# A change to a kernel

A Trainium2 kernel in raw Bass. Each change is traced through the code before it is run; then its result is given, and at the end why.

## The inputs

From the reference program:

~~~python
kernel_name = 'mk_dlrm_tower_d1_rec_r8_5e5980'
~~~

The reference program's inputs, by name, type and shape:

~~~text
r_dense_features: float32 [2048, 128]
ids: int32 [2048, 26]
tbl_0: float32 [1000, 128]
tbl_1: float32 [1250, 128]
tbl_2: float32 [12500, 128]
tbl_3: float32 [125000, 128]
tbl_4: float32 [1000, 128]
tbl_5: float32 [1000, 128]
tbl_6: float32 [12500, 128]
tbl_7: float32 [1250, 128]
tbl_8: float32 [1000, 128]
tbl_9: float32 [12500, 128]
tbl_10: float32 [12500, 128]
tbl_11: float32 [12500, 128]
tbl_12: float32 [1250, 128]
tbl_13: float32 [1000, 128]
tbl_14: float32 [12500, 128]
tbl_15: float32 [1250, 128]
tbl_16: float32 [12500, 128]
tbl_17: float32 [1000, 128]
tbl_18: float32 [12500, 128]
tbl_19: float32 [1250, 128]
tbl_20: float32 [1250, 128]
tbl_21: float32 [1250, 128]
tbl_22: float32 [1250, 128]
tbl_23: float32 [1000, 128]
tbl_24: float32 [1250, 128]
tbl_25: float32 [1000, 128]
W_top1: float32 [607, 512]
b_top1: float32 [512]
W_top2: float32 [512, 256]
b_top2: float32 [256]
W_top3: float32 [256, 1]
~~~

## The kernel

This version passes the check below. Parts that the changes do not touch are left out, as marked.

~~~python
from contextlib import ExitStack
import concourse.bass as bass
from concourse import mybir
P = 128
ALU = mybir.AluOpType
ACT = mybir.ActivationFunctionType
F32 = mybir.dt.float32
I32 = mybir.dt.int32
U32 = mybir.dt.uint32
# ... lines 10 to 17 stand in the diff
    H1, H2 = w1.shape[1], w2.shape[1]
    M1, M2 = H1 // P, H2 // P
    PAIRS = N * (N - 1) // 2
    R = 2 * P
    ROUNDS = B // R
    assert D == P and B % (2 * R) == 0 and w1.shape[0] == 2 * D + PAIRS and N == VECTORS
    PASSES = ROUNDS // 2
# ... lines 25 to 35 left out
    NP = 32
    PAIR = 2 * N
    SLOT = 64
    assert QS * SLOT == 2 * 512 and PAIR <= SLOT
    NR = N - len(SPREAD)
    groups = [list(range(a, min(a + 4, NR))) for a in range(0, NR, 4)]
    NG = len(groups)
    X = len(SPREAD)
    V = tables[SPREAD[0] - 1].shape[0]
    KP = 125
    KH = 4
    KT = [tables[f - 1].shape[0] // KP for f in SPREAD]
    T0 = [sum(KT[:n]) for n in range(X + 1)]
# ... lines 49 to 54 stand in the diff
    NB = 3
    LOADS = X // NB
    assert X == 9 and NG == 5 and H % RING == 0 and X % NB == 0 and LOADS % 2 == 1
    with ExitStack() as ctx:
        def sb(name, shape, dt=F32):
            return ctx.enter_context(nc.sbuf_tensor(name, shape, dt))
        def ps(name, shape):
            return ctx.enter_context(nc.psum_tensor(name, shape, F32))
        def sem(name):
            return ctx.enter_context(nc.semaphore(name))
        ident = sb("ident", [P, P])
        idx_sb = sb("idx_sb", [P, 4, NR - 1], I32)
        idx = [idx_sb[:, v] for v in range(4)]
        rows = [sb(f"rows{u}", [P, NR, D]) for u in range(2)]
        vecs = [sb(f"vecs{s}", [P, 2, P, NP]) for s in range(2)]
        inter = sb("inter", [P, JG, P])
        x_hi = sb("x_hi", [P, JG + 1, R], F32R)
        x_lo = sb("x_lo", [P, JG + 1, R], F32R)
# ... lines 73 to 75 left out
        small = sb("small", [P, M1 + 2 * M2])
        b1_sb, b2_sb, w3_sb = small[:, 0:M1], small[:, M1:M1 + M2], small[:, M1 + M2:]
        h1_sb = sb("h1_sb", [P, M1, R])
        h2_sb = h1_sb[:, 0:M2, :]
        w_dense1, w_dense2 = [w2_sb[:, m * (M1 // 2):(m + 1) * (M1 // 2), :].rearrange("p m n -> p (m n)") for m in range(2)]
        assert (M1 // 2) * H2 == H1
        ids_sb = [sb(f"ids_sb{n}", [P, NB, R], I32) for n in range(2)]
        ids_first = w2_sb[:, 0:NB, :].bitcast(I32)
        assert H2 == R and LOADS == 3
        y_wide = sb("y_wide", [P, 2 * R])
        y_sb = y_wide[0:1].rearrange("p (r n) -> p r n", r=2)
        unread = y_wide[64:P, 0:448]
        row_of_i = [inter[:, n, 0:kt].bitcast(I32) for n, kt in enumerate((LONG, SHORT))]
# ... lines 89 to 94 stand in the diff
        W_PIECES = ((0, 2), (4, 5), (2, 4))
        FIRST_W, DENSE_W, LAST_W = range(X, X + 3)
        PIECES = [*range(X), FIRST_W, DENSE_W, LAST_W]
        N_PIECES = X + len(W_PIECES)
# ... lines 99 to 111 stand in the diff
            if n == DENSE_W:
                return w_dense1
            return h1_sb[:].rearrange("p m r -> p (m r)")
        late_ps = ps("late_ps", [P, 2, 512])
        row_ps = late_ps[:, 0]
        row_of = {LONG: row_ps[:, 0:LONG], SHORT: row_ps[:, LONG:LONG + SHORT]}
        turn_ps = [late_ps[:, 1], *(ps(f"turn_ps{k}", [P, 512])[:] for k in range(2))]
        dots_ps = ps("dots_ps", [P, QS, SLOT])
        last_dots_ps = late_ps[:].rearrange("p k (s c) -> p (k s) c", c=SLOT)
        mlp_ps = [ps(f"mlp_ps{m}", [P, 512])[:, 0:R] for m in range(2)]
# ... lines 122 to 128 stand in the diff
        rows_cast = sem("rows_cast")
        ids_in = [sem(f"ids_in{n}") for n in range(2)]
        ids_first_in = sem("ids_first_in")
# ... lines 132 to 137 stand in the diff
        dense_w_in = sem("dense_w_in")
        mlp_w_in = sem("mlp_w_in")
        dense_w_sum = sem("dense_w_sum")
# ... lines 141 to 144 left out
        gathered = [[sem(f"gathered{u}_{k}") for k in range(NG)] for u in range(2)]
        tiles_begun = sem("tiles_begun")
        pauses_begun = sem("pauses_begun")
        pauses_made = sem("pauses_made")
# ... lines 149 to 151 left out
        compared = sem("compared")
        onehot_used = sem("onehot_used")
        fetched = sem("fetched")
# ... lines 155 to 167 left out
        def groups_of(tiles):
            return (tiles + 2) * NG
        def static(i):
            return isinstance(i, int)
        def items_made(i, r, k=0):
            return i * (2 * X) + (r + 1) * X + k
        def halves_made(i, r, k=0):
            return i * (2 * H) + (r + 1) * H + H0[k]
        def part_buffer(k, h):
            return onehot[(H0[k] + h) % RING]
        def ids_place(r, k):
            return (r + 1 + k // NB) % 2
        def ids_count(i, r, k):
            before = (r + 1) * LOADS + k // NB
            return i * (LOADS * 16) + (before // 2 + 1 - (before > LOADS - 1 and before % 2 == 0)) * 16
        turns = []
        for k in range(X):
            turns.append(("item", 0, k))
            if k in FIRST_TURNS:
                turns.append(("rows", 0, FIRST_TURNS.index(k)))
        for n in range(ROUNDS - 1):
            if n:
                turns += [("rows", 2 * n, 0), ("rows", 2 * n, 1), ("item", n + 1, 0)]
                turns += [("rows", 2 * n, k) for k in range(2, NG)]
                turns += [("item", n + 1, 1), ("item", n + 1, 2), *(("rows", 2 * n + 1, k) for k in range(NG))]
            else:
# ... lines 194 to 202 stand in the diff
            kind, a, k = turns[n]
            if kind == "item":
# ... lines 205 to 216 stand in the diff
                step((i, 1), (i, 0))
                step((i + 1, 0), (i, 1))
            last_step(PASSES - 1)
        block = ctx.enter_context(nc.Block())
        @block.sync
        def _(sp):
            def load_idx(i, v):
                sp.dma_start(idx[v][:], ids[bass.ds(i * (4 * P) + v * P, P), :]).then_inc(idx_in[v], 16)
            def load_dense(i, v):
                u = v % 2
                sp.dma_start(rows[u][:, 0, :], dense[bass.ds(i * (4 * P) + v * P, P), :]).then_inc(dense_in[u], 16)
            def load_table(n):
                src = tables[SPREAD[n] - 1].rearrange("(p t) d -> p (t d)", t=KT[n])
                for a, b in ((0, 112), (112, KP)):
                    sp.dma_start(staged_piece(n)[a:b], src[a:b]).then_inc(staged[n], 16)
            def load_ids(i, r, n, place=None):
                r, n = r + n // LOADS, n % LOADS
                if not (static(i) and i == 0 and r == -1):
                    done = (r * LOADS + n + LOADS - 2) // LOADS - 1
                    last = (n - 2) % LOADS * NB + NB
                    sp.wait_ge(compared, halves_made(i, done) + H0[last])
                if place is None:
                    place, filled = ids_sb[ids_place(r, n * NB)], ids_in[ids_place(r, n * NB)]
                else:
                    filled = ids_first_in
                src = ids_by_round[bass.ds(i * 2 + r + 1, 1), n * NB * R:(n + 1) * NB * R]
                sp.dma_start(place[0:KP].rearrange("p k n -> p (k n)"), src.to_broadcast([KP, NB * R])).then_inc(filled, 16)
            load_idx(0, 0)
            load_ids(0, -1, 0)
            load_table(0)
            load_table(1)
            load_ids(0, -1, 1)
            load_ids(0, -1, 2, ids_first)
# ... lines 250 to 255 left out
            for n in range(8, X):
                sp.wait_ge(lo_made, split_count((n - 8) * 2 + 1))
                load_table(n)
            sp.dma_start(staged_piece(FIRST_W), w1_laid[:, 0:2 * H1]).then_inc(staged[FIRST_W], 16)
# ... lines 260 to 262 left out
            load_ids(0, -1, 3)
            sp.wait_ge(compared, H)
            sp.dma_start(staged_piece(DENSE_W), w1_laid[:, 4 * H1:5 * H1]).then_inc(staged[DENSE_W], 16)
            sp.dma_start(w_dense2, w1[D + PAIRS:2 * D + PAIRS, :]).then_inc(dense_w_in, 16)
            sp.dma_start(small[:], small_laid[:, :]).then_inc(mlp_w_in, 16)
            load_ids(0, -1, 4)
            def load_last_w1():
                sp.wait_ge(lo_made, split_count(FIRST_W))
                sp.dma_start(staged_piece(LAST_W), w1_laid[:, 2 * H1:4 * H1]).then_inc(staged[LAST_W], 16)
# ... lines 272 to 277 stand in the diff
                load_idx(i + 1, v)
            def write_y(i, r):
                sp.wait_ge(y_kept, i * 2 + r + 1)
                sp.dma_start(out[bass.ds((i * 2 + r) * R, R), :].rearrange("t o -> o t"), y_sb[:, r, :]).then_inc(
# ... lines 282 to 296 stand in the diff
                write_y(i, 0)
# ... lines 298 to 308 stand in the diff
        def _(pool):
            PAUSES = NR - 1
            def pause(i, v, n):
# ... lines 312 to 318 stand in the diff
                pool.wait_ge(idx_in[v], i * 16 + 16)
                pool.wait_ge(transposed, i * (4 * NG) + groups_of(v - 1))
# ... lines 321 to 327 stand in the diff
                                in_offset=bass.IndirectOffsetOnAxis(ap=idx[v][:, s - 1:s].bitcast(U32), axis=0),
                            ).then_inc(gathered[v % 2][k], 16)
                            pause(i, v, s - 1)
            for n, kt in enumerate((LONG, SHORT)):
                pool.iota(row_of_i[n], pattern=[[1, kt]], base=0, channel_multiplier=kt).then_inc(rows_counted, 1)
            pool.iota(mask_i, pattern=[[-1, JG]], base=0, channel_multiplier=1).then_inc(mask_begun, 1)
            pool.memset(ident[:], 1.0).then_inc(ident_set, 1)
            pool.wait_ge(ident_set, 1)
            pool.affine_select(out=ident[:], in_=ident[:], compare_op=ALU.is_equal, fill=0.0, base=0,
# ... lines 337 to 353 stand in the diff
                        pe.wait_ge(*taken(turn_of["rows", i * 4 + v, k] - 3))
                    bank = bank_of("rows", i * 4 + v, k)
                    for n, s in enumerate(group):
                        last = pe.transpose(bank[:, n * P:(n + 1) * P], rows[u][:, s, :], ident[:])
                    last.then_inc(transposed, 1)
            def dots(i, v, u, place=dots_ps):
                vs = vecs[v // 2][:, v % 2]
                first = static(i) and i == 0 and v == 0
                if u == 0:
                    end = (i * 4 + v + 1) * NG
# ... lines 364 to 374 stand in the diff
                for h in range(2):
                    for n in range(QS):
                        b = u * UNITS * 2 * QS + h * 2 * QS + n * 2
                        last = pe.matmul(place[h * 64:h * 64 + 64, n, 0:PAIR],
                                         vs[:, b:b + 2, :].rearrange("p b f -> p (b f)"), vs[:, b:b + 2, 0:N],
                                         start=True, stop=True)
                    last.then_inc(dots_done, 1)
            def fetch(i, r, k):
                before = halves_made(i, r, k)
                turn = turn_of["item", i * 2 + r + 1, k]
                bank = turn_ps[turn % 3][:, 0:R]
                for h, (a, n) in enumerate(PARTS[k]):
                    pe.wait_ge(compared, before + h + 1)
                    if h == 0 and turn >= 3:
                        pe.wait_ge(*taken(turn - 3))
                    for t in range(a, a + n):
                        for part in (t_hi, t_lo):
# ... lines 392 to 397 stand in the diff
                for m in ms:
                    if m == 0:
                        pe.wait_ge(lo_made, N_PIECES)
                        pe.wait_ge(x_hi_made, parts)
                        if not (static(i) and i == 0 and r == 0):
# ... lines 403 to 405 left out
                    for at in range(3 * (JG + 1)):
# ... lines 407 to 412 left out
                        last = pe.matmul(mlp_ps[m % 2], w[:, jj, m * P:(m + 1) * P], x[:, jj, :],
                                         start=(at == 0), stop=(at == 3 * (JG + 1) - 1))
                    last.then_inc(h1_done, 1)
            def layer2(i, r, m):
                if m == 0:
                    pe.wait_ge(mlp_w_in, 32)
                    pe.wait_ge(relu1_done, i * (2 * M1) + (r + 1) * M1)
                for k in range(M1):
# ... lines 421 to 427 stand in the diff
                                     start=(k == 0), stop=(k == M2 - 1))
                last.then_inc(y_done, 1)
            def end_of_layers(i):
                parts, before = i * 8 + 8, i * (2 * M1) + M1
                pe.wait_ge(x_hi_made, parts - 1)
                pe.wait_ge(x_lo_made, parts - 1)
                pe.wait_ge(inter_by_act, i * (4 * NA) + 3 * NA + PER_UNIT)
                pe.wait_ge(inter_by_dve, i * (4 * ND) + 3 * ND + PER_UNIT)
# ... lines 436 to 443 stand in the diff
                        else:
                            jj, w, x = at - 2 * JG, w_hi, x_lo
                        if m == 0 and at == 0:
# ... lines 447 to 449 left out
                        last = pe.matmul(end_ps[m], w[:, jj, m * P:(m + 1) * P], x[:, jj, :],
                                         start=False, stop=(at == 3 * JG - 1))
                    last.then_inc(h1_done, 1)
                pe.wait_ge(y_kept, i * 2 + 1)
                for ks in (range(M1 - 1), (M1 - 1,)):
                    for m in range(M2):
                        for k in ks:
                            pe.wait_ge(relu1_done, before + k + 1)
                            last = pe.matmul(mlp_ps[m], w2_sb[:, k, m * P:(m + 1) * P], h1_sb[:, k, :],
                                             start=(k == 0), stop=(k == M1 - 1))
                        if M1 - 1 in ks:
                            last.then_inc(h2_done, 1)
                for k in range(M2):
                    pe.wait_ge(relu2_done, i * (2 * M2) + M2 + k + 1)
                    last = pe.matmul(end_ps[0][0:1], w3_sb[:, k:k + 1], end_h2_sb[:, k, :],
                                     start=(k == 0), stop=(k == M2 - 1))
                last.then_inc(y_done, 1)
            def stay_busy(bank, n):
                for _ in range(n):
                    pe.transpose(bank[:, 0:P], ident[:], ident[:])
            pe.sem_inc(transposed, groups_of(0))
            def step(now, prev):
                i, r = now
                v = r * 2
                if prev:
                    transpose_rows(i, v, (0, 1))
                    fetch(i, r, 0)
                    transpose_rows(i, v, (2, 3, 4))
                    layer1(*prev, 0)
                else:
                    for k in range(X):
                        pe.wait_ge(lo_made, split_count(k))
                        fetch(0, -1, k)
                        if k == 1:
                            pe.wait_ge(ident_made, 1)
                        if k in FIRST_TURNS:
                            transpose_rows(i, v, (FIRST_TURNS.index(k),))
                dots(i, v, 0)
                if not prev:
                    fetch(i, r, 0)
                fetch(i, r, 1)
                if prev:
                    layer1(*prev, 1)
                else:
                    transpose_rows(i, v + 1, (0, 1))
                fetch(i, r, 2)
                dots(i, v, 1)
                if prev:
                    transpose_rows(i, v + 1, (0, 1))
                    layer1(*prev, 2)
                    layer1(*prev, 3)
                transpose_rows(i, v + 1, (2, 3, 4))
                fetch(i, r, 3)
                dots(i, v + 1, 0)
                fetch(i, r, 4)
                if prev:
                    layer2(*prev, 0)
                fetch(i, r, 5)
                dots(i, v + 1, 1)
                fetch(i, r, 6)
                if prev:
                    layer2(*prev, 1)
                fetch(i, r, 7)
                if prev:
                    layer3(*prev)
# ... lines 515 to 520 stand in the diff
                dots(i, 2, 1)
                transpose_rows(i, 3, (0, 1))
# ... lines 523 to 540 stand in the diff
        def products_of(q, a, n, place=dots_ps):
            o = q % 2 * N
            return place[q * 32:q * 32 + N, :, o + a:o + a + n].rearrange("p s j -> p j s")
# ... lines 544 to 548 left out
        def _(act):
            def copy_fetched(i, r, *ks):
                for k in ks:
                    act.wait_ge(onehot_used, halves_made(i, r, k) + len(PARTS[k]))
# ... lines 553 to 559 stand in the diff
            def take_vectors(i, v, *ks):
                for k in ks:
                    assert ((i * 4 + v) * NG + k) % 2 == 0
                    copy_vecs(act, nc.scalar.copy, i, v, k, vecs_by_act)
            def zero_pads(s):
                nc.scalar.copy(vecs[s][:, :, :, N:], inter[:, 0:2, :].rearrange("p t (b o) -> p t b o", o=1).to_broadcast(
                    [P, 2, P, NP - N])).then_inc(pads_zero, 1)
            def take_products(i, v, u, place=dots_ps):
                if u == 0 and not (static(i) and i == 0 and v == 0):
                    act.wait_ge(x_lo_made, i * 8 + v * 2)
                for q in range(Q):
                    act.wait_ge(dots_done, i * (8 * UNITS) + v * 2 * UNITS + u * 2 + q // 2 + 1)
                    for g in range(Q):
                        nc.scalar.copy(inter_of(u, q, g, 0, count[g]),
                                       products_of(q, g * JG, count[g], place)).then_inc(inter_by_act, 1)
            def split_dense(i, v):
                mine = slice((v % 2) * P, (v % 2 + 1) * P)
                nc.scalar.copy(x_hi[:, JG, mine].rearrange("p (h two s) -> p h two s", two=2, s=QS),
                               in_turn(vecs[v // 2][:, v % 2, :, 0])).then_inc(x_hi_made, 1)
            def split_input(i, v, dense_too=True):
                mine = slice((v % 2) * P, (v % 2 + 1) * P)
                if dense_too:
                    split_dense(i, v)
                act.wait_ge(inter_by_act, i * (4 * NA) + (v + 1) * NA)
                act.wait_ge(inter_by_dve, i * (4 * ND) + (v + 1) * ND)
                nc.scalar.copy(x_hi[:, 0:JG, mine], inter[:]).then_inc(x_hi_made, 1)
            def rectify1(i, r, *ms):
                for m in ms:
                    if m == 0:
                        act.wait_ge(mlp_w_in, 32)
# ... lines 590 to 596 stand in the diff
                                         bias=b2_sb[:, m:m + 1]).then_inc(relu2_done, 1)
            def step(now, prev):
                i, r = now
# ... lines 600 to 605 left out
                else:
                    for n in range(3):
                        split(n)
                    act.wait_ge(pads_zero, 1)
                    zero_pads(0)
                    for n in range(X):
                        copy_fetched(0, -1, n)
                        if n + 3 < X:
                            split(n + 3)
                        if n in FIRST_TURNS[::2]:
                            take_vectors(i, v, FIRST_TURNS.index(n))
                    act.wait_ge(lo_made, split_count(X - 1))
# ... lines 618 to 625 left out
                else:
                    split(FIRST_W)
                    take_vectors(i, v + 1, 1)
                copy_fetched(i, r, 2)
                take_products(i, v, 1)
                if prev:
                    take_vectors(i, v + 1, 1)
# ... lines 633 to 638 stand in the diff
                take_products(i, v + 1, 0)
                copy_fetched(i, r, 4, 5)
                take_products(i, v + 1, 1)
                copy_fetched(i, r, 6)
                if prev:
                    rectify2(*prev, 0, 1)
                else:
                    split(LAST_W)
                split_input(i, v + 1)
# ... lines 648 to 653 stand in the diff
                take_products(i, 2, 1)
                take_vectors(i, 3, 1)
                rectify1(i, 0, 3)
                split_input(i, 2)
# ... lines 658 to 667 stand in the diff
                for m in range(M2):
                    act.wait_ge(h2_done, i * (2 * M2) + M2 + m + 1)
                    nc.scalar.activation(end_h2_sb[:, m, :], mlp_ps[m], ACT.Relu,
                                         bias=b2_sb[:, m:m + 1]).then_inc(relu2_done, 1)
            written_out(step, last_step)
        @block.vector
        def _(dve):
            def compare(i, r, k, first=0, last=None):
                r, k = r + k // X, k % X
                before = halves_made(i, r, k)
                for h, (a, n) in list(enumerate(PARTS[k]))[first:last]:
                    home = ids_sb[ids_place(r, k)][0:KP, k % NB, :]
                    if r < 0 and k >= (LOADS - 1) * NB:
                        home = ids_first[0:KP, k % NB, :]
                        if h == 0:
                            dve.wait_ge(ids_first_in, 16)
                    elif h == 0:
                        dve.wait_ge(ids_in[ids_place(r, k)], ids_count(i, r, k))
                    if not (static(before) and before + h < RING):
                        dve.wait_ge(onehot_used, before + h - RING + 1)
                    dve.tensor_tensor(
# ... lines 689 to 694 stand in the diff
                dve.tensor_copy(row_of[kt], row_of_i[n]).then_inc(rows_cast, 1)
            dve.wait_ge(rows_cast, 2)
            def split(n):
                dve.wait_ge(hi_made, split_count(n))
                dve.tensor_tensor(piece(n, False), staged_piece(n), piece(n, True).bitcast(F32),
                                  ALU.subtract).then_inc(lo_made, 1)
# ... lines 701 to 714 left out
            def sum_dense_weights():
                dve.wait_ge(dense_w_in, 16)
                dve.wait_ge(staged[DENSE_W], 16)
                dense_part = staged_piece(DENSE_W)
                dve.tensor_tensor(dense_part, dense_part, w_dense2, ALU.add).then_inc(dense_w_sum, 1)
            def take_vectors(i, v, *ks):
                for k in ks:
                    assert ((i * 4 + v) * NG + k) % 2 == 1
                    copy_vecs(dve, dve.tensor_copy, i, v, k, vecs_by_dve)
            def merge_products(i, v, u, place=dots_ps):
                for q in range(Q):
                    dve.wait_ge(inter_by_act, i * (4 * NA) + v * NA + u * PER_UNIT + (q + 1) * Q)
                    dve.sem_inc(quadrants_begun, 1)
                    for g, (c, n) in enumerate(merged):
                        a = c - g * JG
                        dve.copy_predicated(
                            inter_of(u, q, g, a, n),
                            mask[g * 32:g * 32 + N, a:a + n].rearrange("p (j s) -> p j s", s=1).to_broadcast([N, n, QS]),
                            products_of(q, c + SECOND, n, place)).then_inc(inter_by_dve, 1)
            def split_dense(i, v):
# ... lines 735 to 737 left out
                dve.tensor_tensor(turned[1], in_turn(vecs[v // 2][:, v % 2, :, 0]), turned[0].bitcast(F32),
                                  ALU.subtract).then_inc(x_lo_made, 1)
            def split_input(i, v, dense_too=True):
                mine = slice((v % 2) * P, (v % 2 + 1) * P)
                if dense_too:
                    split_dense(i, v)
                dve.wait_ge(x_hi_made, i * 8 + v * 2 + 2)
                dve.tensor_tensor(x_lo[:, 0:JG, mine], inter[:], x_hi[:, 0:JG, mine].bitcast(F32),
                                  ALU.subtract).then_inc(x_lo_made, 1)
            def keep_y(i, r, bank=mlp_ps[0]):
# ... lines 748 to 750 left out
                dve.tensor_copy(in_turn(y_sb[:, r, :]),
                                bank[0:1].rearrange("p (h two s) -> p h two s", two=2, s=QS)).then_inc(y_kept, 1)
            def step(now, prev):
                i, r = now
                v = r * 2
                if prev:
                    take_vectors(i, v, 1, 3)
                    compare(i, r, 1)
                    compare(i, r, 2)
                else:
                    compare(0, -1, 0)
                    compare(0, -1, 1)
                    make_mask()
                    split(0)
                    for k in range(1, X):
                        split(k)
                        if k + 1 < X:
                            compare(0, -1, k + 1)
# ... lines 769 to 771 left out
                    compare(i, r, 0)
                    compare(i, r, 1)
                merge_products(i, v, 0)
                if not prev:
                    compare(i, r, 2)
                    take_vectors(i, v + 1, 0)
                    split(FIRST_W)
                compare(i, r, 3)
# ... lines 780 to 782 left out
                if prev:
                    take_vectors(i, v + 1, 0)
                else:
# ... lines 786 to 791 stand in the diff
                merge_products(i, v + 1, 0)
                compare(i, r, 6)
                compare(i, r, 7)
                merge_products(i, v + 1, 1)
                compare(i, r, 8)
# ... lines 797 to 803 stand in the diff
                take_vectors(i, 2, 1, 3)
                merge_products(i, 2, 0)
                merge_products(i, 2, 1)
                take_vectors(i, 3, 0, 2)
                split_input(i, 2)
                split_dense(i, 3)
                take_vectors(i, 3, 4)
                merge_products(i, 3, 0)
                merge_products(i, 3, 1, last_dots_ps)
                keep_y(i, 0)
                split_input(i, 3, False)
                keep_y(i, 1, end_ps[0])
            written_out(step, last_step)
TABLES = [f"tbl_{f}" for f in range(26)]
INPUTS = ["r_dense_features", "ids", *TABLES, "W_top1", "b_top1", "W_top2", "b_top2", "W_top3"]
def columns_of_pairs():
    pairs = {}
# ... lines 821 to 826 left out
    assert len({frozenset(p) for p in ((i, j) for (i, _), j in pairs.items())}) == len(pairs) == 351
    return pairs
def lay_out_w1(w1):
    import numpy as np
    n, d = VECTORS, 128
    laid = np.zeros((128, 5, w1.shape[1]), w1.dtype)
    for (i, c), j in columns_of_pairs().items():
        g, jj = divmod(c, 4)
        a, b = sorted((ORDER[i], ORDER[j]))
        laid[32 * g + i, jj] = w1[d + a * n - a * (a + 1) // 2 + b - a - 1]
    laid[:, 4] = w1[:d]
    return laid.reshape(128, -1)
def kernel(**inputs):
    import numpy as np
    import concourse.bacc as bacc
    from concourse.bass_utils import run_bass_kernel_spmd
    nc = bacc.Bacc("TRN2", target_bir_lowering=False, num_devices=1, dynamic_dma_scratch_size=2048)
    given = {name: np.ascontiguousarray(inputs[name]) for name in INPUTS}
    given["W_top1_laid"] = lay_out_w1(given["W_top1"])
# ... lines 846 to 852 stand in the diff
    for name, a in given.items():
        arrays[f"in_{name}"] = a
# ... lines 855 to 861 stand in the diff
~~~

## The check

Each version is built for the chip and then run in the instruction-level simulator with its race detector on. The run must end, and the outputs must be finite and agree with the reference within bounds. A version can fail by a data race, a semaphore race, a deadlock, NaN or inf, wrong values, a read of memory that it has not written, or a refusal by the build. The simulator fills memory that was never written with NaN and refuses most reads of bytes that still belong to an earlier tile. The race detector takes semaphore waits and drains, with what follows from them, as order. Queue order serves between TensorE's matmuls and transposes, except in the row-tile case below; on another engine it does not order a compute instruction's write after an earlier compute instruction's read, whatever the distance. It also counts as data races, when nothing orders them, two engines on one PSUM bank and 32-partition quadrant, reads included; two matmuls from different row tiles of one tiling mode into one bank and quadrant; and two Pool instructions in which different Q7 cores both read or both write the same 16 partitions, the cores being counted from each operand's start partition. A wait on an engine's compute instruction covers its earlier compute instructions. Most reads of SBUF or PSUM bytes last written under another tensor's name are refused, padding included.

## Change 1, to the kernel above

~~~diff
--- before.py
+++ after.py
@@ -10,8 +10,9 @@
 F32R = mybir.dt.float32r
 VECTORS = 27
 SPREAD = (1, 5, 6, 9, 14, 18, 24, 26, 2)
+ADDED = 25
 ORDER = [f for f in range(VECTORS) if f not in SPREAD] + list(SPREAD)
-def dlrm_tower(nc, dense, ids, ids_by_round, tables, w1, w1_laid, w2, small_laid, out):
+def dlrm_tower(nc, dense, ids, ids_by_round, ids_added, tables, w1, w1_laid, w2, small_laid, out):
     B, D = dense.shape
     F = len(tables)
     N = F + 1
@@ -49,6 +50,9 @@
     LONG, SHORT = max(KT), min(KT)
     assert all(tables[f - 1].shape[0] == KP * KT[n] for n, f in enumerate(SPREAD))
     PARTS = [{8: ((0, 4), (4, 4)), 10: ((0, 3), (3, 3), (6, 2), (8, 2))}[kt] for kt in KT]
+    assert ORDER[NR - 1] == ADDED and tables[ADDED - 1].shape[0] == KP * LONG
+    ADDED_PARTS = PARTS[KT.index(LONG)]
+    LAST_TILES = (2 * ROUNDS - 2, 2 * ROUNDS - 1)
     H0 = [sum(len(p) for p in PARTS[:n]) for n in range(X + 1)]
     H = H0[X]
     RING = 4
@@ -89,6 +93,8 @@
         mask_i = inter[:, 2, 0:JG].bitcast(I32)
         mask_f = inter[:, 3, 0:JG]
         t_hi = sb("t_hi", [P, T0[X], D], F32R)
+        with nc.sbuf_tensor("t_added", [P, LONG * D], F32) as t_added:
+            pass
         t_lo = sb("t_lo", [P, T0[X], D], F32R)
         mask = sb("mask", [P, JG], I32)
         onehot = [sb(f"onehot{n}", [P, KH, R], F32R) for n in range(RING)]
@@ -99,13 +105,17 @@
         SIZE = SHORT * D
         assert 8 * SIZE <= 2 * P * NP and SIZE == 2 * H1 == M1 * R and sorted(PIECES) == list(range(N_PIECES))
         def split_count(n):
-            return PIECES.index(n) + 1
+            return PIECES.index(n) + 1 if n < N_PIECES else n + 1
         def piece(n, hi):
+            if n == N_PIECES:
+                return (t_hi if hi else t_lo)[0:KP, 0:LONG].rearrange("p t d -> p (t d)")
             if n < X:
                 return (t_hi if hi else t_lo)[0:KP, T0[n]:T0[n + 1]].rearrange("p t d -> p (t d)")
             a, b = W_PIECES[n - X]
             return (w_hi if hi else w_lo)[:, a:b, :].rearrange("p j n -> p (j n)")
         def staged_piece(n):
+            if n == N_PIECES:
+                return t_added[0:KP]
             if n < X:
                 at = (n if n < 8 else (n - 8) * 2) * SIZE
                 return vecs[1][:].rearrange("p t b n -> p (t b n)")[0:KP, at:at + KT[n] * D]
@@ -122,7 +132,8 @@
         flat_dots_ps = dots_ps[:].rearrange("p s c -> p (s c)")
         end_ps = [turn_ps[1][:, 0:R], turn_ps[2][:, 0:R], flat_dots_ps[:, 0:R], flat_dots_ps[:, 512:512 + R]]
         assert M1 == len(end_ps)
-        end_h2_sb = rows[0][:, 0:M2 * R // D, :].rearrange("p s d -> p (s d)").rearrange("p (m r) -> p m r", r=R)
+        first_h2_sb, end_h2_sb = [rows[0][:, a:a + M2 * R // D, :].rearrange("p s d -> p (s d)").rearrange("p (m r) -> p m r", r=R)
+                                  for a in (M2 * R // D, 0)]
         ident_set = sem("ident_set")
         ident_made = sem("ident_made")
         rows_counted = sem("rows_counted")
@@ -132,6 +143,8 @@
         mask_begun = sem("mask_begun")
         mask_steps = sem("mask_steps")
         staged = [sem(f"staged{n}") for n in range(N_PIECES)]
+        added_in = sem("added_in")
+        ids_added_in = sem("ids_added_in")
         hi_made = sem("hi_made")
         lo_made = sem("lo_made")
         pads_zero = sem("pads_zero")
@@ -194,9 +207,11 @@
                 turns += [("item", 1, 0), ("item", 1, 1), ("rows", 1, 0), ("rows", 1, 1), ("item", 1, 2)]
                 turns += [("rows", 1, k) for k in range(2, NG)]
             turns += [("item", n + 1, k) for k in range(3, X)]
-        turns += [("rows", 2 * ROUNDS - 2, k) for k in range(NG)] + [("rows", 2 * ROUNDS - 1, k) for k in range(NG)]
+        turns += [("rows", 2 * ROUNDS - 2, k) for k in range(NG)] + [("item", ROUNDS - 1, X)] + [("rows", 2 * ROUNDS - 1, k) for k in range(NG)]
         turn_of = {turn: n for n, turn in enumerate(turns)}
-        assert len(turn_of) == len(turns) == ROUNDS * (X + 2 * NG)
+        assert len(turn_of) == len(turns) == ROUNDS * (X + 2 * NG) + 1
+        def gathered_of(tile, k):
+            return [s for s in groups[k] if tile not in LAST_TILES or ORDER[s] != ADDED]
         def bank_of(*turn):
             return turn_ps[turn_of[turn] % 3]
         def taken(n):
@@ -205,12 +220,6 @@
                 return fetched, a * X + k + 1
             kk = a * NG + k
             return (vecs_by_dve if kk % 2 else vecs_by_act), kk // 2 + 1
-        def passes(eng, step, last_step):
-            step((0, 0), None)
-            with eng.Fori(0, PASSES - 1) as i:
-                step((i, 1), (i, 0))
-                step((i + 1, 0), (i, 1))
-            last_step(PASSES - 1)
         def written_out(step, last_step):
             step((0, 0), None)
             for i in range(PASSES - 1):
@@ -272,6 +281,14 @@
             def load_w2():
                 sp.wait_ge(lo_made, split_count(DENSE_W))
                 sp.dma_start(w2_sb[:], w2.rearrange("(m p) n -> p m n", p=P)).then_inc(mlp_w_in, 16)
+            def load_added(i):
+                sp.wait_ge(onehot_used, halves_made(i, 0, 2))
+                src = tables[ADDED - 1].rearrange("(p t) d -> p (t d)", t=LONG)
+                for a, b in ((0, 112), (112, KP)):
+                    sp.dma_start(t_added[a:b], src[a:b]).then_inc(added_in, 16)
+            def load_ids_added(i):
+                sp.wait_ge(compared, halves_made(i, 0) + H0[2 * NB])
+                sp.dma_start(ids_sb[ids_place(1, 0)][0:KP, 0, :], ids_added[:, :].to_broadcast([KP, R])).then_inc(ids_added_in, 16)
             def refill(i, v):
                 sp.wait_ge(transposed, i * (4 * NG) + groups_of(v + 1))
                 load_dense(*((i, v + 2) if v < 2 else (i + 1, v - 2)))
@@ -282,15 +299,21 @@
                     out_written[r], 16)
             def step(now, prev):
                 i, r = now
+                last = now == (PASSES - 1, 0)
                 load_ids(i, r, 2)
                 refill(i, r * 2)
-                load_ids(i, r, 3)
+                if last:
+                    load_added(i)
+                    load_ids_added(i)
+                else:
+                    load_ids(i, r, 3)
                 if not prev:
                     load_last_w1()
                 refill(i, r * 2 + 1)
                 if not prev:
                     load_w2()
-                load_ids(i, r, 4)
+                if not last:
+                    load_ids(i, r, 4)
                 if prev:
                     write_y(*prev)
             def last_step(i):
@@ -298,11 +321,9 @@
                 write_y(i, 1)
             for r in range(2):
                 sp.sem_inc(out_written[r], 16)
-            passes(sp, step, last_step)
+            written_out(step, last_step)
             for r in range(2):
                 sp.wait_ge(out_written[r], 16 + 16 * PASSES)
-            for n in range(LOADS - 1):
-                sp.wait_ge(ids_in[ids_place(1, n * NB)], ids_count(PASSES - 1, 1, n * NB))
             for v in range(2):
                 sp.wait_ge(idx_in[v], 16 * (PASSES + 1))
         @block.gpsimd
@@ -312,7 +333,7 @@
                 if static(i) and i == 0 and v == 0 and n == 0:
                     pool.wait_ge(ident_made, 1)
                 else:
-                    pool.wait_ge(pauses_made, i * (4 * PAUSES) + v * PAUSES + n)
+                    pool.wait_ge(pauses_made, i * (4 * PAUSES) + v * PAUSES + n - (static(i) and i * 4 + v == LAST_TILES[1]))
                 pool.sem_inc(pauses_begun, 1)
                 pool.memset(unread, 0.0).then_inc(pauses_made, 1)
             def gather_tile(i, v):
@@ -321,7 +342,7 @@
                 pool.sem_inc(tiles_begun, 1)
                 for k, group in enumerate(groups):
                     for s in group:
-                        if ORDER[s]:
+                        if ORDER[s] and not (static(i) and s not in gathered_of(i * 4 + v, k)):
                             f = ORDER[s]
                             nc.gpsimd.indirect_dma_start(
                                 out=rows[v % 2][:, s, :], out_offset=None, in_=tables[f - 1][:, :],
@@ -337,17 +358,20 @@
                                pattern=[[-1, P]], channel_multiplier=1).then_inc(ident_made, 1)
             for v in range(4):
                 gather_tile(0, v)
-            with pool.Fori(0, PASSES - 1) as i:
+            with pool.Fori(0, PASSES - 2) as i:
                 for v in range(4):
                     gather_tile(i + 1, v)
+            for v in range(4):
+                gather_tile(PASSES - 1, v)
         @block.tensor
         def _(pe):
             def transpose_rows(i, v, ks):
                 u = v % 2
                 for k in ks:
-                    group = groups[k]
-                    n_gathers = len([s for s in group if ORDER[s]])
-                    pe.wait_ge(gathered[u][k], i * (32 * n_gathers) + (v // 2 + 1) * 16 * n_gathers)
+                    n_gathers = len([s for s in groups[k] if ORDER[s]])
+                    group = gathered_of(i * 4 + v, k)
+                    pe.wait_ge(gathered[u][k], i * (32 * n_gathers) + (v // 2 + 1) * 16 * n_gathers
+                               - 16 * (len(groups[k]) - len(group)))
                     if k == 0:
                         pe.wait_ge(dense_in[u], i * 32 + (v // 2 + 1) * 16)
                     if turn_of["rows", i * 4 + v, k] >= 3:
@@ -364,11 +388,11 @@
                     pe.wait_ge(vecs_by_act, (end + 1) // 2)
                     pe.wait_ge(vecs_by_dve, end // 2)
                     if v % 2 == 0:
-                        pe.wait_ge(fetched, items_made(i, v // 2))
+                        pe.wait_ge(fetched, items_made(i, v // 2) + (i * 4 + v in LAST_TILES))
                     if first:
                         pe.wait_ge(pads_zero, 2)
                 if place is last_dots_ps:
-                    pe.wait_ge(fetched, items_made(i, v // 2))
+                    pe.wait_ge(fetched, items_made(i, v // 2) + 1)
                 elif not (first and u == 0):
                     pe.wait_ge(inter_by_act, i * (4 * NA) + v * NA + u * PER_UNIT)
                     pe.wait_ge(inter_by_dve, i * (4 * ND) + v * ND + u * PER_UNIT)
@@ -392,6 +416,21 @@
                             last = pe.matmul(bank, part[0:KP, T0[k] + t, :], part_buffer(k, h)[0:KP, t - a, :],
                                              start=(t == 0 and part is t_hi),
                                              stop=(t == KT[k] - 1 and part is t_lo))
+                    last.then_inc(onehot_used, 1)
+            def fetch_added(i):
+                before = halves_made(i, 1)
+                turn = turn_of["item", ROUNDS - 1, X]
+                bank = turn_ps[turn % 3][:, 0:R]
+                pe.wait_ge(lo_made, split_count(N_PIECES))
+                for h, (a, n) in enumerate(ADDED_PARTS):
+                    pe.wait_ge(compared, before + h + 1)
+                    if h == 0:
+                        pe.wait_ge(*taken(turn - 3))
+                    for t in range(a, a + n):
+                        for part in (t_hi, t_lo):
+                            last = pe.matmul(bank, part[0:KP, t, :], onehot[(before + h) % RING][0:KP, t - a, :],
+                                             start=(t == 0 and part is t_hi),
+                                             stop=(t == LONG - 1 and part is t_lo))
                     last.then_inc(onehot_used, 1)
             def layer1(i, r, *ms):
                 parts = i * 8 + (r + 1) * 4
@@ -421,7 +460,7 @@
                     last = pe.matmul(mlp_ps[m], w2_sb[:, k, m * P:(m + 1) * P], h1_sb[:, k, :],
                                      start=(k == 0), stop=(k == M1 - 1))
                 last.then_inc(h2_done, 1)
-            def layer3(i, r):
+            def layer3(i, r, h2_sb=h2_sb):
                 pe.wait_ge(relu2_done, i * (2 * M2) + (r + 1) * M2)
                 for k in range(M2):
                     last = pe.matmul(mlp_ps[0][0:1], w3_sb[:, k:k + 1], h2_sb[:, k, :],
@@ -436,8 +475,10 @@
                 for m in range(M1):
                     for n, (w, x) in enumerate(((w_hi, x_hi), (w_lo, x_hi), (w_hi, x_lo))):
                         pe.matmul(end_ps[m], w[:, JG, m * P:(m + 1) * P], x[:, JG, :], start=(n == 0), stop=False)
-                stay_busy(mlp_ps[1], 14)
+                layer2(i, 0, 1)
                 for m in range(M1):
+                    if m == 1:
+                        layer3(i, 0, first_h2_sb)
                     for at in range(3 * JG):
                         if at < 2 * JG:
                             jj, w, x = at // 2, (w_hi, w_lo)[at % 2], x_hi
@@ -515,6 +556,7 @@
                 fetch(i, r, 8)
             def last_step(i):
                 transpose_rows(i, 2, range(NG))
+                fetch_added(i)
                 layer1(i, 0, 0)
                 dots(i, 2, 0)
                 layer1(i, 0, 1, 2)
@@ -523,18 +565,16 @@
                 layer1(i, 0, 3)
                 transpose_rows(i, 3, (2,))
                 layer2(i, 0, 0)
-                stay_busy(row_ps, 32)
+                stay_busy(row_ps, 6)
                 transpose_rows(i, 3, (3,))
-                layer2(i, 0, 1)
                 stay_busy(row_ps, 4)
                 transpose_rows(i, 3, (4,))
                 dots(i, 3, 0)
                 dots(i, 3, 1, last_dots_ps)
-                layer3(i, 0)
                 end_of_layers(i)
             written_out(step, last_step)
         def copy_vecs(eng, copy, i, v, k, done):
-            a, n = groups[k][0], len(groups[k])
+            a, n = groups[k][0], len(gathered_of(i * 4 + v, k))
             eng.wait_ge(transposed, groups_of(i * 4 + v) + k + 1)
             copy(vecs[v // 2][:, v % 2, :, a:a + n],
                  bank_of("rows", i * 4 + v, k)[:, 0:n * P].rearrange("p (f b) -> p b f", f=n)).then_inc(done, 1)
@@ -553,7 +593,10 @@
                     nc.scalar.copy(vecs[(r + 1) % 2][:, :, :, NR + k],
                                    bank_of("item", i * 2 + r + 1, k)[:, 0:R].rearrange("p (t b) -> p t b", t=2)).then_inc(fetched, 1)
             def split(n):
-                act.wait_ge(staged[n], 32 if n < X else 16)
+                if n == N_PIECES:
+                    act.wait_ge(added_in, 32)
+                else:
+                    act.wait_ge(staged[n], 32 if n < X else 16)
                 if n == DENSE_W:
                     act.wait_ge(dense_w_sum, 1)
                 nc.scalar.copy(piece(n, True), staged_piece(n)).then_inc(hi_made, 1)
@@ -590,7 +633,11 @@
                     act.wait_ge(h1_done, i * (2 * M1) + r * M1 + m + 1)
                     nc.scalar.activation(h1_sb[:, m, :], mlp_ps[m % 2], ACT.Relu,
                                          bias=b1_sb[:, m:m + 1]).then_inc(relu1_done, 1)
-            def rectify2(i, r, *ms):
+            def copy_added(i):
+                act.wait_ge(onehot_used, halves_made(i, 1) + len(ADDED_PARTS))
+                nc.scalar.copy(vecs[1][:, :, :, NR - 1],
+                               bank_of("item", ROUNDS - 1, X)[:, 0:R].rearrange("p (t b) -> p t b", t=2)).then_inc(fetched, 1)
+            def rectify2(i, r, *ms, h2_sb=h2_sb):
                 for m in ms:
                     act.wait_ge(h2_done, i * (2 * M2) + r * M2 + M2)
                     nc.scalar.activation(h2_sb[:, m, :], mlp_ps[m], ACT.Relu,
@@ -633,6 +680,8 @@
                     rectify1(*prev, 2, 3)
                 else:
                     split(DENSE_W)
+                if now == (PASSES - 1, 0):
+                    split(N_PIECES)
                 split_input(i, v)
                 take_vectors(i, v + 1, 3)
                 copy_fetched(i, r, 3)
@@ -648,6 +697,7 @@
                 copy_fetched(i, r, 7, 8)
             def last_step(i):
                 take_vectors(i, 2, 0, 2, 4)
+                copy_added(i)
                 rectify1(i, 0, 0)
                 take_products(i, 2, 0)
                 rectify1(i, 0, 1, 2)
@@ -658,10 +708,10 @@
                 act.wait_ge(*taken(turn_of["rows", i * 4 + 3, 0]))
                 split_dense(i, 3)
                 take_vectors(i, 3, 3)
-                rectify2(i, 0, 0, 1)
                 take_products(i, 3, 0)
                 take_products(i, 3, 1, last_dots_ps)
                 split_input(i, 3, False)
+                rectify2(i, 0, 0, 1, h2_sb=first_h2_sb)
                 for m in range(M1):
                     act.wait_ge(h1_done, i * (2 * M1) + M1 + m + 1)
                     nc.scalar.activation(h1_sb[:, m, :], end_ps[m], ACT.Relu, bias=b1_sb[:, m:m + 1]).then_inc(relu1_done, 1)
@@ -689,6 +739,16 @@
                         part_buffer(k, h)[0:KP, 0:n],
                         home.rearrange("p (o r) -> p o r", o=1).to_broadcast([KP, n, R]),
                         row_of[KT[k]][0:KP, a:a + n].rearrange("p (t o) -> p t o", o=1).to_broadcast([KP, n, R]),
+                        ALU.is_equal).then_inc(compared, 1)
+            def compare_added(i):
+                before = halves_made(i, 1)
+                dve.wait_ge(ids_added_in, 16)
+                for h, (a, n) in enumerate(ADDED_PARTS):
+                    dve.wait_ge(onehot_used, before + h - RING + 1)
+                    dve.tensor_tensor(
+                        onehot[(before + h) % RING][0:KP, 0:n],
+                        ids_sb[ids_place(1, 0)][0:KP, 0:1, :].to_broadcast([KP, n, R]),
+                        row_of[LONG][0:KP, a:a + n].rearrange("p (t o) -> p t o", o=1).to_broadcast([KP, n, R]),
                         ALU.is_equal).then_inc(compared, 1)
             dve.wait_ge(rows_counted, 2)
             for n, kt in enumerate((LONG, SHORT)):
@@ -786,6 +846,8 @@
                     split(DENSE_W)
                 take_vectors(i, v + 1, 2)
                 split_input(i, v)
+                if now == (PASSES - 1, 0):
+                    split(N_PIECES)
                 take_vectors(i, v + 1, 4)
                 compare(i, r, 4)
                 compare(i, r, 5)
@@ -797,7 +859,10 @@
                 split_input(i, v + 1)
                 if not prev:
                     split(LAST_W)
-                compare(i, r, 9)
+                if now == (PASSES - 1, 0):
+                    compare_added(i)
+                else:
+                    compare(i, r, 9)
                 if prev:
                     keep_y(*prev)
             def last_step(i):
@@ -846,7 +911,8 @@
     given["small_laid"] = np.concatenate([given[name].reshape(-1, 128).T for name in ("b_top1", "b_top2", "W_top3")], axis=1)
     ids = given["ids"]
     given["ids"] = np.concatenate([ids, ids[:256]])[:, [f - 1 for f in ORDER[1:VECTORS - len(SPREAD)]]]
-    by_item = np.concatenate([ids, ids[:256]])[:, [f - 1 for f in SPREAD]]
+    by_item = ids[:, [f - 1 for f in SPREAD]]
+    given["ids_added"] = ids[-256:, ADDED - 1].reshape(1, 256)
     given["ids_by_round"] = by_item.reshape(-1, 256, len(SPREAD)).transpose(0, 2, 1).reshape(-1, len(SPREAD) * 256)
     given = {name: np.ascontiguousarray(a) for name, a in given.items()}
     arrays, aps = {}, {}
@@ -855,7 +921,7 @@
         aps[name] = nc.dram_tensor(f"in_{name}", a.shape, mybir.dt.from_np(a.dtype), kind="ExternalInput").ap()
     batch = aps["r_dense_features"].shape[0]
     out = nc.dram_tensor("out", (batch, 1), F32, kind="ExternalOutput").ap()
-    dlrm_tower(nc, aps["r_dense_features"], aps["ids"], aps["ids_by_round"], [aps[t] for t in TABLES], aps["W_top1"],
+    dlrm_tower(nc, aps["r_dense_features"], aps["ids"], aps["ids_by_round"], aps["ids_added"], [aps[t] for t in TABLES], aps["W_top1"],
                aps["W_top1_laid"], aps["W_top2"], aps["small_laid"], out)
     r = run_bass_kernel_spmd(nc, [arrays], core_ids=[0])
     return r.results[0]["out"]
~~~

### Trace

1. The hunks in order.
- Signature: `ADDED = 25` and a new argument `ids_added`.
- Constants: `ADDED_PARTS`, `LAST_TILES`.
- SBUF: `t_added` is opened and closed just before `t_lo`, so they share an address.
- `split_count`, `piece`, `staged_piece`: a case `n == N_PIECES`.
- `first_h2_sb`, `end_h2_sb`: two parts of `rows[0]`.
- Semaphores `added_in`, `ids_added_in`.
- `turns`: one more item turn. `gathered_of` drops field 25 in the last two tiles.
- SP: `load_added`, `load_ids_added`, two `load_ids` calls dropped on the last step, `written_out` in place of `passes`, end waits on `ids_in` removed.
- Pool: one gather fewer in each of the last two tiles, pause counts less one, last pass static.
- PE: gather counts, `fetched` counts, `fetch_added`; `layer2(i, 0, 1)` and `layer3` moved into `end_of_layers`.
- ACT: `split(N_PIECES)`, `copy_added`, `rectify2` moved after `split_input(i, 3, False)`.
- DVE: `compare_added`, `split(N_PIECES)`; its `last_step` is not touched.
- Host: `ids_added` made, `by_item` no longer padded.

2. Field selection. `ORDER` keeps 18 unspread fields, 0 to 25 without eight of the spread ones; 26 is spread, so `ORDER[17]` is 25. With NR = 18 the groups are four of four and `[16, 17]`. For the last tiles group 4 becomes `[16]`. `copy_vecs` then takes n = 1, writing column 16, and column 17 comes from `copy_added`. Both tiles of the last round lie in `vecs[1]`, which `copy_added` writes. Column coverage is complete.

3. Does `t_added` overwrite live `t_lo`? `load_added` waits `onehot_used >= halves_made(i, 0, 2)`, the count after the last matmul of `fetch(i, 0, 1)`. Items 0 and 1 hold at least 16 tiles, and `t_added` covers LONG = 10. Later fetches of this step start at T0[2]. ACT reads `t_added` after `added_in` 32 and writes `t_hi[.., 0:10]`. DVE waits `hi_made >= 13` (12 pieces plus this one), reads `t_added` and writes `t_lo` over the same elements in place. PE waits `lo_made >= 13`. Each read is under the name last written, so this closes.

4. Ids. `load_ids_added` waits `compared >= halves_made(i, 0) + H0[6]`. The replaced `load_ids(i, 0, 3)` has r = 1, n = 0, done = 4//3 - 1 = 0 and last = 6, the same value. Slot `ids_place(1, 0)` = 0 held items 3 to 5, now consumed. The unpadded `ids_by_round` has ROUNDS rows; the highest row read is 2(PASSES-2)+3 = ROUNDS-1. The removed end waits belonged to loads that are gone.

5. One-hot and fetch counts. `compare_added` writes ring slots before..before+3 with `onehot_used >= before+h-3`; parts are 3, 3, 2, 2, at most KH = 4. `fetch_added` waits each. `taken` for the new turn gives `fetched >= (ROUNDS-1)*9 + 10` = ROUNDS*9 + 1, matching `items_made(i, 1) + 1`. PE order (tile 2's transposes, `fetch_added`, then tile 3's) matches the inserted turn.

6. Pool. Tile LAST_TILES[0] makes pauses n = 0..15 on a base of i*68+34. The next tile's base is i*68+51 less 1, as subtracted. The gather count for group 4 falls by 16 on each parity, each having one last tile. This closes.

7. PSUM banks. `stay_busy(row_ps, ...)` overwrites the row numbers, last read by `compare_added`; PE has waited `compared` to before+4. `last_dots_ps` covers `turn_ps[0]`; `dots(i, 3, 0)` has waited for all copies of tile 3, and the `+1` covers the added item whatever its rotation.

8. SP and the split on the last step. Could `split(N_PIECES)` close a cycle? ACT waits for a DMA that needs only `fetch(i, 0, 1)`, and DVE's compares of items 0 to 3 precede its own split. `load_ids_added` needs item 5, compared after that split; `load_added` is issued earlier on SP. There is no cycle here.

9. The moved layers, data first. `layer2(i, 0, 1)` writes `mlp_ps[1]` after all `relu1_done`. `h1_sb` is rewritten only after `h1_done` of the end layers, later on PE. `first_h2_sb` is `rows[0][:, 4:8]`, and the end half is `[:, 0:4]`; the last readers, tile 2's transposes, precede `h2_done`. The data use is sound.

10. The moved layers, waits. Is `layer3` now behind something that depends on it? In `end_of_layers`:
`for m in range(M1): if m == 1: layer3(i, 0, first_h2_sb)`, followed by `for at in range(3 * JG)`.
So `layer3` is issued after the complete `at` loop of m = 0. That loop's last third reads `x_lo` through `jj, w, x = at - 2 * JG, w_hi, x_lo`, all R columns, tile 3's half included.

The waits at the top go only to `x_lo_made >= parts - 1` with parts = i*8 + 8. Each tile gives two `x_lo_made` increments, dense and products. The first seven of the pass are tiles 0 to 2 and tile 3's dense part; the eighth is tile 3's `split_input(i, 3, False)`. The m = 0 loop must therefore wait for the eighth before its `x_lo` matmuls.

11. Who makes the eighth increment? DVE's `last_step`, unchanged, ends:
`merge_products(i, 3, 1, last_dots_ps)`, `keep_y(i, 0)`, `split_input(i, 3, False)`, `keep_y(i, 1, end_ps[0])`.
DVE issues in order, and `keep_y(i, 0)` stands before the split. It copies `mlp_ps[0][0:1]`, which `layer3(i, 0)` writes with `last.then_inc(y_done, 1)`. At that point `y_done` is i*2 from earlier rounds; the copy needs i*2 + 1.

The wait lines inside `keep_y` (748 to 750) and lines 447 to 449 are left out. `y_done` is the only increment on `layer3`'s last matmul, and `x_lo_made` the only one on the split, so the left-out waits are likely on those two.

12. The cycle, written out:
- PE stops in m = 0 before the `x_lo` third, needing `x_lo_made` = i*8 + 8.
- DVE makes that only in `split_input(i, 3, False)`, behind `keep_y(i, 0)`.
- `keep_y(i, 0)` needs `y_done` = i*2 + 1.
- That comes from `layer3(i, 0, first_h2_sb)`, issued on PE at m = 1, after m = 0.

Before the change `layer3(i, 0)` was called ahead of `end_of_layers`, so `keep_y(i, 0)` could finish before PE needed the split. ACT does not break the loop: `rectify2` follows its own `split_input(i, 3, False)`, which waits only for the products, so `relu2_done` arrives, yet PE is not at `layer3`.

13. Could another increment rescue it? `y_done` has two sources in the last pass, this `layer3` and the final layer after the whole `end_of_layers` loop, which is later still. There is none.

14. Weighing. Table reuse, counts, banks and host layout close. The circular wait between PE and DVE in the last step does not depend on timing. Were the unprinted `x_lo` wait absent, the result would be a data race instead, but the `parts - 1` wait points to a later wait for `parts`. The forecast is a deadlock at the last round.

Verdict before the run: it deadlocks (chance of passing: 5 in 100).

### Result

The version deadlocked.

~~~text
DeadlockException: Deadlock detected!
simulate(): machine quiescent with 46 timeline(s) still parked — deadlock:
  core 0 I-193: parked on SemWait { wait: SyncWait { sync_type: semaphore, id: 165, ant_name: Some("y_kept"), wait_mode: sem_ge_imm, wait_value: Some(7), wait_reg: None }, receive_overhead_ns: 0 }
  core 0 I-5240: parked on SemWait { wait: SyncWait { sync_type: semaphore, id: 130, ant_name: Some("x_lo_made"), wait_mode: sem_ge_imm, wait_value: Some(32), wait_reg: None }, receive_overhead_ns: 29 }
~~~

## Trying a fix

Step 12 found it. With four passes, `x_lo_made` 32 is its i*8 + 8 at i = 3, likely PE's unprinted wait, and `y_kept` 7 is SP's `write_y(3, 0)` awaiting `keep_y(3, 0)`. The split must precede that copy on DVE; the moved `layer3` can then stay.

~~~diff
--- before.py
+++ after.py
@@ -876,6 +876,6 @@
                 merge_products(i, 3, 0)
                 merge_products(i, 3, 1, last_dots_ps)
+                split_input(i, 3, False)
                 keep_y(i, 0)
-                split_input(i, 3, False)
                 keep_y(i, 1, end_ps[0])
             written_out(step, last_step)
~~~

The split needs only `x_hi_made`, which ACT supplies before `rectify2`, so PE finishes m = 0, issues `layer3`, and `keep_y(i, 0)` follows. PE still waits for `y_kept` before it rewrites `mlp_ps[0]`. No count changes, and the split's write of `x_lo` is ordered after `layer1` through ACT's split. The remaining risk is a second fault in the end layers, which the deadlock kept from running; the printed waits there look complete. Chance of passing: 88 in 100.

The patched version passed the check.

The run confirms that the deadlock is gone and that no second fault stood behind it in the simulator; the patched version was not run on a chip. The patch cures the fault. It gives up no possible overlap and no part of the change, since the moved `layer3` already needs the split. The try reads `y_kept` 7 as SP's: PE has the same wait, `i*2 + 1`, but further down its stream. Its reading of PE's wait for `x_lo_made` guesses at a left-out line, and says so.

## Why change 1 failed

The rule is that an engine issues in order, so a copy that waits for a later instruction of PE must not stand ahead of the split that PE needs before it reaches that instruction. It comes from the code's waits and the in-order streams. The Trainium skill's PSUM page gives VectorE as strict FIFO and matmuls in program order, so a chip would hang as well (not run). Before the change, `layer3(i, 0)` ahead of `end_of_layers(i)` protected DVE's order.

The trace in hindsight. The trace's forecast was right, and steps 10 to 12 decided it. The trace gave i*2 + 1 as a count of `y_done`; it did not name the `y_kept` wait that the message prints. Step 8 is too narrow where it says that the DMA needs only `fetch(i, 0, 1)`: SP issues `load_added` behind `load_ids(i, r, 2)` and `refill(i, r * 2)`, which wait for the compares of item 2 and for the transposes of the pass's tile 0. Neither needs the split, so its conclusion stands.

Steps 10 and 11 rested on left-out lines, and step 11 said so. The result shows that a wait for the eighth `x_lo_made` increment exists, so step 14's data-race alternative falls away. The message does not print `y_done`, but the pass of the patched version, which only moves `keep_y(i, 0)` behind the split, bears out that the copy held the split back.

To carry over. When a producer such as `layer3` is moved later in one engine's stream, check the consumer engine's order: whatever is queued behind its wait for that producer must not be needed by the work now placed ahead of it.
